# A change to a kernel

A Trainium2 kernel in raw Bass. Each change is traced through the code before it is run; then its result is given, and at the end why.

## The inputs

The reference program's inputs, by name, type and shape:

~~~text
L0_attn_hidden_states: float32 [32, 256, 128]
L0_attn_rel_pos: float32 [1]
L0_attn_Wq: float32 [128, 128]
L0_attn_Wk: float32 [128, 128]
L0_attn_Wv: float32 [128, 128]
L0_attn_Wo: float32 [128, 128]
L0_ffn_w_router: float32 [16, 128]
L0_ffn_gate_up_proj: float32 [16, 128, 512]
L0_ffn_down_proj: float32 [16, 256, 128]
L0_ffn_w_gate: float32 [256, 128]
L0_ffn_w_up: float32 [256, 128]
L0_ffn_w_down: float32 [128, 256]
L1_attn_Wq: float32 [128, 128]
L1_attn_bq: float32 [128]
L1_attn_Wk: float32 [128, 128]
L1_attn_bk: float32 [128]
L1_attn_Wv: float32 [128, 128]
L1_attn_bv: float32 [128]
L1_attn_Wo: float32 [128, 128]
L1_attn_bo: float32 [128]
L1_ffn_attention_mask: float32 [4, 1, 512, 512]
L1_ffn_position_ids: int32 [4, 512]
L1_ffn_router_w: float32 [128, 1]
L1_ffn_router_b: float32 [1]
L1_ffn_wq: float32 [128, 128]
L1_ffn_wk: float32 [128, 128]
L1_ffn_wv: float32 [128, 128]
L1_ffn_wo: float32 [128, 128]
L1_ffn_w1: float32 [128, 512]
L1_ffn_w2: float32 [512, 128]
L1_ffn_ln1: float32 [128]
L1_ffn_ln2: float32 [128]
~~~

## The kernel

This version passes the check below. Parts that the changes do not touch are left out, as marked.

~~~python
from contextlib import ExitStack
import numpy as np
import concourse.bass as bass
from concourse import mybir
F32 = mybir.dt.float32
BF16 = mybir.dt.bfloat16
I32 = mybir.dt.int32
U32 = mybir.dt.uint32
ALU = mybir.AluOpType
ACT = mybir.ActivationFunctionType
AX = mybir.AxisListType
P = 128
B, S, D = 32, 256, 128
TPS = S // P
NT = B * TPS
LN_EPS = 1e-5
RH, RD = 8, D // 8
RPAD = 32
RT = P // RPAD
# ... lines 20 to 27 stand in the diff
    engine.wait_ge(sem, count)
def after_apart(engine, sem, count, always):
    engine.wait_ge(*always)
    after(engine, sem, count)
def pipeline(engine, steps, n, first):
    def written(it):
        for step, lag in steps:
            if 0 <= it - lag < n:
                step(it - lag, (it - lag) % 2, (it - lag) // 2)
    for it in range(first):
        written(it)
    with engine.Fori(first // 2, n // 2) as k:
        for turn in range(2):
            for step, lag in steps:
                c = turn - lag
                step(k * 2 + c, c % 2, k + c // 2)
    for it in range(n, n + 1 + max(lag for _, lag in steps)):
        written(it)
FIRST = 8
X_PARTS = (1, 4, 8, B)
# ... lines 48 to 57 left out
    def sbuf(self, name, shape, dtype=F32):
        return self.ctx.enter_context(self.nc.sbuf_tensor(name, shape, dtype))
    def psum(self, name, shape, dtype=F32):
        return self.ctx.enter_context(self.nc.psum_tensor(name, shape, dtype))
    def sem(self, name):
        self.sems.append(self.nc.alloc_semaphore(name))
        return self.sems[-1]
def retention_phase(nc, w, keep):
    with Memory(nc) as m:
        x_sb, h2_all, h2T_all, logits_all = keep["x"], keep["h2"], keep["h2T"], keep["logits"]
        ident = keep["ident"]
# ... lines 69 to 71 left out
        wo = m.sbuf("r_wo", [P, D])
        router = m.sbuf("r_router", [P, NE])
        decay = m.sbuf("r_decay", [P, RH, P])
        q_decay = m.sbuf("r_q_decay", [P, P])
        q_scale = m.sbuf("r_q_scale", [P, PAR])
        k_decay = m.sbuf("r_k_decay", [P, D])
        own_head = m.sbuf("r_own_head", [P, D])
# ... lines 79 to 103 left out
        h2 = m.sbuf("r_h2", [P, 2, TPS, D])
        h2T = m.sbuf("r_h2T", [P, 2, S])
# ... lines 106 to 111 left out
        loaded_late = m.sem("r_loaded_late")
        x_loaded = [m.sem(f"r_x_loaded{i}") for i in range(len(X_PARTS))]
        zeroed = m.sem("r_zeroed")
# ... lines 115 to 144 left out
        h2_kept = m.sem("r_h2_kept")
        h2T_done = m.sem("r_h2T_done")
        h2T_copied = m.sem("r_h2T_copied")
# ... lines 148 to 158 stand in the diff
        @block.sync
        def _(sp):
            for part, end in enumerate(X_PARTS):
                tiles = slice(TPS * X_PARTS[part - 1] if part else 0, TPS * end)
                sp.dma_start(x_sb[:, tiles], w["x"][:, tiles]).then_inc(x_loaded[part], 16)
# ... lines 164 to 166 left out
                if part == 1:
                    for to, name in LATE_LOADS:
                        sp.dma_start(to[:], w[name]).then_inc(loaded_late, 16)
            sp.wait_ge(loaded, LOADED)
            sp.wait_ge(loaded_late, LOADED_LATE)
        @block.gpsimd
        def _(pool):
            nc.gpsimd.memset(half[:], -0.5).then_inc(zeroed, 1)
            nc.gpsimd.memset(eps[:], LN_EPS).then_inc(zeroed, 1)
            nc.gpsimd.memset(zeros[:], 0.0).then_inc(zeroed, 1)
            pool.wait_ge(zeroed, 3)
            def inv_std(s, p, mv, stats_done, ve, minus_mean, ve_done, rstd, rstd_done, shift, shift_done, used):
                after(pool, stats_done, s + 1)
                after(pool, rstd_done, s)
                nc.gpsimd.tensor_tensor(ve[:], mv[:, p, :, 1], eps[:], ALU.add).then_inc(ve_done, 1)
# ... lines 182 to 187 left out
                nc.gpsimd.tensor_tensor(shift[:, p], minus_mean[:], rstd[:, p], ALU.mult).then_inc(shift_done, 1)
            def inv_std1(s, p, r):
                inv_std(s, p, mv1, stats1_done, ve1, minus_mean1, ve1_done, rstd1, rstd1_done, shift1, shift1_done, h_done)
# ... lines 191 to 203 stand in the diff
            def decay_q(s, p, r):
                if isinstance(s, int) and s == 0:
                    pool.wait_ge(loaded_late, LOADED_LATE)
                after(pool, qT_copied, s + 1)
                after(pool, q_late_done, s)
                nc.gpsimd.tensor_tensor(q_sum[:], qT[:, p, 0, P:], qT[:, p, 1, P:], ALU.add).then_inc(q_sum_done, 1)
                after(pool, q_sum_done, s + 1)
                after(pool, oT_sum, s - 1)
                nc.gpsimd.tensor_tensor(q_late[:, p], q_sum[:], q_decay[:], ALU.mult).then_inc(q_late_done, 1)
            pipeline(pool, [(keep_h2, 6), (decay_q, 3), (inv_std1, 0), (keep_h2T, 6), (inv_std2, 4)], B, FIRST)
        @block.vector
        def _(dve):
# ... lines 216 to 236 left out
            def mask_state(s, p, r):
                after(dve, state_sum, s + 1)
                after(dve, oT_sum, s - 1)
                nc.vector.tensor_tensor(state[:, p], ps_kv[:, 3], own_head[:], ALU.mult).then_inc(state_done, 1)
            def decay_scores(tile):
                def step(s, p, r):
                    if isinstance(s, int) and s == 0 and tile == 0:
                        dve.wait_ge(loaded_late, LOADED_LATE)
# ... lines 245 to 250 left out
            def residual(s, p, r):
                after(dve, y_done, s + 1)
                tiles = x_sb[:, bass.ds(s * TPS, TPS), :]
                nc.vector.tensor_tensor(tiles, tiles, ps_tail[:, 0:S].rearrange("p (t d) -> p t d", t=TPS),
                                        ALU.add).then_inc(x1_done, 1)
# ... lines 256 to 267 left out
            pipeline(dve, [D_[0], D_[1], (mask_state, 3), (residual, 4), D_[2], (stats1_of, 0), (settle1, 0), D_[3],
                           (moments1, 0), (stats2_of, 4), (settle2, 4), (decayed_k, 2), (moments2, 4)], B, FIRST)
        @block.scalar
        def _(act):
# ... lines 272 to 280 stand in the diff
                                               bias=shift[:, p, t:t + 1], scale=rstd[:, p, t:t + 1])
                ins.then_inc(done, 1)
# ... lines 283 to 286 left out
            def norm2(s, p, r):
                after(act, shift2_done, s + 1)
                after(act, h2T_done, s - 1)
                after(act, h2_kept, s - 1)
                norm(s, p, h2, rstd2, shift2, h2_done)
            def copy_qkv(s, p, r):
                if isinstance(s, int) and s == 0:
                    act.wait_ge(loaded, LOADED)
                    act.wait_ge(zeroed, 5)
# ... lines 296 to 314 left out
            def copy_h2T(s, p, r):
# ... lines 316 to 318 left out
                nc.scalar.copy(h2T[:, p], ps_tail[:, 0:S]).then_inc(h2T_copied, 1)
            def copy_logits(s, p, r):
                after(act, logits_sum, s + 1)
                nc.scalar.copy(logits_all[:, bass.ds(s * TPS, TPS), :],
                               ps_tail[:, 0:TPS * NE].rearrange("p (t e) -> p t e", t=TPS)).then_inc(logits_kept, 1)
            pipeline(act, [(norm1, 1), (copy_oT, 4), (copy_h2T, 6), (norm2, 5), (copy_hT, 1), (copy_qkv, 2),
                           (copy_logits, 6), (prepare, 0)], B, FIRST)
            act.wait_ge(prepared, PREPARED)
        @block.tensor
        def _(pe):
# ... lines 329 to 351 left out
            def scores(s, p, r):
# ... lines 353 to 355 left out
                for c in range(TPS):
                    for tile in range(RT):
                        rows = slice(tile * RPAD, (tile + 1) * RPAD)
# ... lines 359 to 362 left out
            def sum_values(s, p, r):
# ... lines 364 to 370 left out
                for c in range(TPS):
                    for a in range(PAR):
                        for tile in range(RT):
                            rows = slice(tile * RPAD, (tile + 1) * RPAD)
# ... lines 375 to 403 left out
def constants():
# ... lines 405 to 407 left out
    decay = np.where(gap >= 0, gamma[:, None, None] ** np.maximum(gap, 0), 0.0).transpose(1, 0, 2)
    head = np.arange(D) // RD
    q_decay = gamma[head][:, None] ** (i[None, :] + 1)
    k_decay = gamma[head][None, :] ** (P - 1 - i[:, None])
    own = head[:, None] == head[None, :]
    q_scale = (head[:, None] % PAR == np.arange(PAR)[None, :]) * RD ** -0.5
    f = lambda a: np.ascontiguousarray(a, dtype=np.float32)
    return {"decay": f(decay), "q_decay": f(q_decay), "k_decay": f(k_decay), "own_head": f(own), "q_scale": f(q_scale),
            "ident": f(np.eye(P))}
def pad_heads(wo, size):
    groups = D // size * RPAD // P
    padded = np.zeros((groups, P // RPAD, RPAD, D), wo.dtype)
    padded[:, :, :size] = wo.reshape(groups, P // RPAD, size, D)
# ... lines 421 to 439 stand in the diff
        tile_no = m.sbuf("m_tile_no", [1, NX])
        shared_up = m.sbuf("m_shared_up", [P, 2, EB, P])
        w_down = m.sbuf("m_expert_down", [P, NE, EB, D])
        shared_down = m.sbuf("m_shared_down", [P, EB, D])
        best = m.sbuf("m_best", [P, NT])
        score = m.sbuf("m_score", [P, NT])
        first = m.sbuf("m_first", [P, NT])
        chosen = m.sbuf("m_chosen", [P, NT, NE])
        work = m.sbuf("m_work", [P, NT, NE])
        total = m.sbuf("m_total", [P, NE, NT])
        running = m.sbuf("m_running", [P, NE, NT])
        same = m.sbuf("m_same", [P, NE, NT])
        count_i = m.sbuf("m_count_i", [P, NE], I32)
        tiles_i = m.sbuf("m_tiles_i", [P, NE], I32)
        tiles = m.sbuf("m_tiles", [P, NE])
# ... lines 455 to 470 stand in the diff
        loaded = m.sem("m_loaded")
        down_loaded = m.sem("m_down_loaded")
# ... lines 473 to 477 left out
        counted = m.sem("m_counted")
        score_done = m.sem("m_score_done")
        slot_done = m.sem("m_slot_done")
# ... lines 481 to 486 stand in the diff
        down_done = m.sem("m_down_done")
        shared_added = m.sem("m_shared_added")
        xe_loaded = [m.sem(f"m_xe_loaded{i}") for i in range(2)]
# ... lines 490 to 497 left out
        ye_copied = m.sem("m_ye_copied")
        stored = [m.sem(f"m_stored{i}") for i in range(2)]
# ... lines 500 to 502 left out
        def _(sp):
            for to, name in ((before, "before"), (rank, "rank"), (tile_no, "tile_no"), (shared_up, "shared_up"),
# ... lines 505 to 507 left out
            for name, to in keep["late"].items():
                sp.dma_start(to[:], w[name]).then_inc(late_loaded, 16)
# ... lines 510 to 524 stand in the diff
            sp.wait_ge(late_loaded, 16 * len(keep["late"]))
        @block.gpsimd
        def _(pool):
            nc.gpsimd.memset(ones[:], 1.0).then_inc(tables, 1)
# ... lines 529 to 544 stand in the diff
            def chained(ins):
                steps[0] += 1
                ins.then_inc(chain, 1)
                dve.wait_ge(chain, steps[0])
            over_experts = lambda a: a.unsqueeze(2).to_broadcast([P, NT, NE])
            over_tiles = lambda a: a.unsqueeze(1).to_broadcast([P, NT, NE])
            nc.vector.tensor_reduce(best[:], logits[:], AX.X, ALU.max).then_inc(best_done, 1)
            dve.wait_ge(best_done, 1)
            dve.wait_ge(loaded, 16 * LOADS)
            chained(nc.vector.tensor_tensor(work[:], logits[:], over_experts(best[:]), ALU.is_equal))
            chained(nc.vector.tensor_tensor(work[:], work[:], over_tiles(rank[:]), ALU.mult))
            chained(nc.vector.tensor_reduce(first[:], work[:], AX.X, ALU.max))
# ... lines 557 to 564 left out
            flat = lambda a: a[:].rearrange("p e t -> p (e t)")
# ... lines 566 to 569 left out
            chained(nc.vector.tensor_tensor_scan(end[:], ones[:, 0:NE], tiles[:], 0.0, ALU.mult, ALU.add))
            chained(nc.vector.tensor_tensor(base[:], end[:], tiles[:], ALU.subtract))
            chained(nc.vector.tensor_scalar(base[:], base[:], float(P), None, ALU.mult))
            chained(nc.vector.tensor_tensor(running[:], running[:], total[:], ALU.subtract))
            chained(nc.vector.tensor_tensor(running[:], running[:], base[:].unsqueeze(2).to_broadcast([P, NE, NT]),
                                            ALU.add))
            for half in range(2):
                ts = slice(half * NT // 2, (half + 1) * NT // 2)
                ins = nc.vector.tensor_tensor(work[:, ts], bank[4 + half].rearrange("p (t e) -> p t e", e=NE),
                                              running[:, :, ts].rearrange("p e t -> p t e"), ALU.add)
            chained(ins)
            chained(nc.vector.tensor_tensor(work[:], work[:], chosen[:], ALU.mult))
            chained(nc.vector.tensor_reduce(slot_f[:], work[:], AX.X, ALU.add))
# ... lines 583 to 589 stand in the diff
                if not (isinstance(s, int) and s == 3):
                    return
                for half in range(2):
                    some = slice(half * NX // 2, (half + 1) * NX // 2)
                    reached = work[0:1, 0:NX // 2]
                    chained(nc.vector.tensor_tensor(reached, tile_no[:, some].unsqueeze(2).to_broadcast([1, NX // 2, NE]),
                                                    end[0:1].unsqueeze(1).to_broadcast([1, NX // 2, NE]), ALU.is_ge))
                    chained(nc.vector.tensor_reduce(expert_f[:, some], reached, AX.X, ALU.add))
                nc.vector.tensor_scalar(expert_i[:], expert_f[:], float(NE - 1), None, ALU.min).then_inc(expert_done, 1)
            def gated(s, p, r):
                after(dve, gate_done, s + 1)
                after(dve, down_done, s - 1)
                nc.vector.tensor_tensor(hidden[:, p], gate[:, p], bank[2 + p].rearrange("p (f s) -> p f s", f=EB),
                                        ALU.mult).then_inc(hidden_done, 1)
            def add_shared(s, p, r):
                after(dve, down_done, s + 1)
                some = x_sb[:, bass.ds(s * TPS, TPS), :]
                nc.vector.tensor_tensor(some, some, bank[4 + p][:, 0:S].rearrange("p (t d) -> p t d", t=TPS),
                                        ALU.add).then_inc(shared_added, 1)
            pipeline(dve, [(scale, 0), (gated, 1), (add_shared, 3), (find_experts, 0)], B, 4)
            def gated_e(t, p, r):
                after(dve, gate_e_done, t + 1)
                after(dve, hiddenT_done, t - 1)
                nc.vector.tensor_tensor(hidden_e[:, p], gate_e[:, p], banks[:, PAIR * p:PAIR * (p + 1), EF:], ALU.mult
                                        ).then_inc(hidden_e_done, 1)
            def copy_hiddenT(t, p, r):
                after(dve, hiddenT_done, t + 1)
# ... lines 617 to 623 stand in the diff
            nc.scalar.activation(score[:], best[:], ACT.Sigmoid).then_inc(score_done, 1)
            nc.scalar.preload_act_table(ACT.Silu)
            def gate_of(s, p, r):
                after(act, up_done, s + 1)
                after(act, hidden_done, s - 1)
                nc.scalar.activation(gate[:, p], bank[p].rearrange("p (f s) -> p f s", f=EB), ACT.Silu
                                     ).then_inc(gate_done, 1)
            pipeline(act, [(gate_of, 1)], B, 4)
            def copy_xeT(t, p, r):
                after(act, xeT_done, t + 1)
                after(act, up_e_done, t - 1)
                nc.scalar.copy(xeT[:, p], bank[6 + p][:, 0:PAIR * P].rearrange("p (j s) -> p j s", j=PAIR)).then_inc(xeT_copied, 1)
            def gate_of_e(t, p, r):
                after(act, up_e_done, t + 1)
                after(act, hidden_e_done, t - 1)
# ... lines 639 to 645 stand in the diff
        def _(pe):
            pe.wait_ge(loaded, 16 * LOADS)
            pe.wait_ge(tables, 2)
            pe.wait_ge(chosen_done, 1)
            for to, table in ((4, before), (6, ones)):
                for half in range(2):
                    ins = nc.tensor.matmul(bank[to + half], table[:], chosen[:, half * NT // 2:(half + 1) * NT // 2],
# ... lines 653 to 662 left out
            def down(s, p, r):
# ... lines 664 to 667 left out
                for t in range(TPS):
                    for f in range(EB):
                        ins = nc.tensor.matmul(bank[4 + p][:, t * D:(t + 1) * D], hidden[:, p, f, t * P:(t + 1) * P],
                                               shared_down[:, f], start=f == 0, stop=f == EB - 1)
                ins.then_inc(down_done, 1)
            pipeline(pe, [(up, 0), (down, 2)], B, 4)
            pe.wait_ge(shared_added, B)
            pe.wait_ge(expert_done, 1)
            pe.wait_ge(down_loaded, 16)
            def transpose_xe(t, p, r):
# ... lines 678 to 684 stand in the diff
                def step(t, p, r):
                    _, experts[use] = nc.values_load_multi_w_load_instructions(
                        expert_i[0:1, bass.ds(t * PAIR, PAIR)], engines=[mybir.EngineType.PE], min_val=0, max_val=NE - 1)
                return step
            def up_e(t, p, r):
# ... lines 690 to 692 left out
                for j in range(PAIR):
                    ins = nc.tensor.matmul(bank[PAIR * p + j], xeT[:, p, j], w_up[:, expert[j]], start=True, stop=True)
# ... lines 695 to 703 left out
            def down_e(t, p, r):
                expert = experts["down"]
                after(pe, hiddenT_copied, t + 1)
                after(pe, ye_copied, t)
                for j in range(PAIR):
                    for f in range(EB):
                        ins = nc.tensor.matmul(bank[5][:, j * D:(j + 1) * D], hiddenT_e[:, p, j, f],
                                               w_down[:, expert[j], f], start=f == 0, stop=f == EB - 1)
                ins.then_inc(ye_done, 1)
            pipeline(pe, [(read_experts("up"), 2), (read_experts("down"), 5), (up_e, 2), (transpose_xe, 1),
                           (transpose_hidden, 4), (down_e, 5)], NX // PAIR, 10)
def constants2():
# ... lines 716 to 722 stand in the diff
PARTS = 3
PAIRS = PARTS * PARTS
QK_ROWS = PAIRS * AD
EXP_ROWS = QK_ROWS + PARTS
UNIT = 4
M_UNITS = AH // UNIT * TPS
# ... lines 729 to 735 stand in the diff
def last_user(kind, slot, at):
    for back in range(1, 2 * M_UNITS + 1):
        i = at - back
        j = i % (2 * M_UNITS)
        if "me"[j % 2] == kind and SLOT_OF[kind, j // 2] == slot:
            return (0 if i >= 0 else 1), j // 2
    raise ValueError(slot)
def twice(half_factor, n):
    return n * half_factor * 2
def after_most(engine, sem, count, most):
    after(engine, sem, min(count, most) if isinstance(count, int) else count)
def attention_phase(nc, w, keep, out):
# ... lines 748 to 754 stand in the diff
        bq_scaled = m.sbuf("a_bq_scaled", [P, 1])
        ident_b = m.sbuf("a_ident_b", [P, P], BF16)
        zeros = m.sbuf("a_zeros", [P, 1])
# ... lines 758 to 795 left out
        w_tok = keep["w_tok"]
# ... lines 797 to 803 left out
        added = m.sem("a_added")
# ... lines 805 to 854 left out
        def _(sp):
# ... lines 856 to 859 left out
            def store_parts(s, p, r):
                slots = lambda half, first, end: part_dram[p, half, first:end].rearrange("a d h s -> (d h) a s")
                rows = lambda half: part[half * HH * AD:(half + 1) * HH * AD, p].rearrange("r w a s -> r (w a) s")
# ... lines 863 to 868 left out
                for half in range(HALVES):
                    sp.dma_start(slots(half, 0, 2 * PARTS), rows(half)).then_inc(part_stored[p][half], 16)
            def fill(half):
                def step(s, p, r):
                    after(sp, e_filled, ((s - 2) * 4 + 2 * half + 2) * (M_UNITS // 8) * 2)
                    after(sp, part_stored[p][half], twice(16, r + 1))
                    sp.dma_start(q_stack[0:QK_ROWS, p, half],
                                 part_dram[p, half, 0:PARTS].rearrange("a d h s -> (a d) (h s)").unsqueeze(1)
                                 .to_broadcast([PARTS * AD, PARTS, HH * S])).then_inc(filled[p][half], 16)
# ... lines 878 to 888 left out
            def store_x(s, p, r):
                after(sp, y_added, s + 1)
                sp.dma_start(by_token(keep["x_rows"], s), x_sb[:, bass.ds(s * TPS, TPS), :]).then_inc(x_stored[p], 16)
# ... lines 892 to 904 left out
        def _(pool):
# ... lines 906 to 908 left out
            nc.gpsimd.memset(ones_b[:], 1.0).then_inc(preset, 1)
            pool.wait_ge(preset, 4)
# ... lines 911 to 921 stand in the diff
                nc.gpsimd.tensor_tensor(some, some, bo[:].unsqueeze(1).to_broadcast([P, TPS, D]), ALU.add
                                        ).then_inc(biased, 1)
            def inv_std_of(s, p, stats_done, mv, ve, minus_mean, ve_done, rstd, rstd_done, shift, shift_done, used):
                after(pool, stats_done, s + 1)
                after(pool, rstd_done, s)
                nc.gpsimd.tensor_tensor(ve[:], mv[:, p, :, 1], eps[:], ALU.add).then_inc(ve_done, 1)
                after(pool, shift_done, s)
                nc.gpsimd.tensor_tensor(minus_mean[:], zeros[:].to_broadcast([P, TPS]), mv[:, p, :, 0], ALU.subtract
# ... lines 930 to 937 left out
            def inv_std3(s, p, r):
# ... lines 939 to 946 left out
            def split_qk(s, p, r):
# ... lines 948 to 953 left out
            def split_max(half):
                def step(s, p, r):
                    after(pool, m_read, M_UNITS * s + (half + 1) * M_UNITS // 2)
                    after(pool, maxT_done, HALVES * (s - 1) + half + 1)
                    split(max_step, 8 * s + 4 * half, neg_max[:, p, half], max_rest[:], max_part[:, half, :, 0],
                          max_part[:, half, :, 1], max_part[:, half, :, 2], [P, TPS, HH])
                return step
            def pad_v(s, p, r):
                after(pool, v_copied, s + 1)
                after(pool, o_done, AG * (s - 1))
                nc.gpsimd.tensor_tensor(v_pad[:, p, :, :, 0:AD].rearrange("p t h e -> p (t h) e"),
                                        v_tok[:, p].rearrange("p t (h e) -> p (t h) e", h=AH),
                                        zeros[:].unsqueeze(1).to_broadcast([P, TPS * AH, AD]), ALU.add
                                        ).then_inc(v_padded, 1)
            def weigh(s, p, r):
                after(pool, h3_done, s + 1)
                after(pool, w_done, s - 1)
                nc.gpsimd.tensor_tensor(product[:, p], h3[:, p], router[:].unsqueeze(1).to_broadcast([P, TPS, D]),
                                        ALU.mult).then_inc(product_done, 1)
# ... lines 973 to 982 stand in the diff
            nc.vector.memset(v_pad[:], 0.0).then_inc(preset_v, 1)
            dve.wait_ge(preset_v, 1)
            nc.vector.memset(v_pad[:, :, :, :, AD:AD + 1], 1.0).then_inc(preset_v, 1)
            dve.wait_ge(bias_sum, 1)
            nc.vector.tensor_tensor(bo[:], bo[:], ps_misc[:, 0:D], ALU.add)
            nc.vector.tensor_copy(ident_b[:], ident[:])
            nc.vector.tensor_scalar(bq_scaled[:], bq[:], SCALE, None, ALU.mult).then_inc(preset_v, 1)
            def given_added(s, p, r):
                after(dve, added, s + 1)
# ... lines 992 to 1021 left out
            def add_y(s, p, r):
                after(dve, biased, s + 1)
                after(dve, y_done, s + 1)
                some = x_sb[:, bass.ds(s * TPS, TPS), :]
# ... lines 1026 to 1038 left out
            def add_up(s, p, r):
                after(dve, product_done, s + 1)
                nc.vector.tensor_reduce(w_tok[:, bass.ds(s * TPS, TPS)], product[:, p], AX.X, ALU.add).then_inc(w_done, 1)
# ... lines 1042 to 1046 left out
        def _(act):
# ... lines 1048 to 1057 left out
            def norm(s, p, r):
                after(act, shift_done, s + 1)
                after(act, hT_done, s - 1)
                for t in range(TPS):
                    ins = nc.scalar.activation(h[:, p, t], x_sb[:, s * TPS + t, :], ACT.Identity,
                                               bias=shift[:, p, t:t + 1], scale=rstd[:, p, t:t + 1])
                ins.then_inc(h_done, 1)
            def copy_qk(s, p, r):
# ... lines 1066 to 1068 left out
                nc.scalar.activation(qk[:, p, 1], ps_misc[:, S:], ACT.Identity, bias=bk[:]).then_inc(qk_copied, 1)
# ... lines 1070 to 1091 left out
            def norm3(s, p, r):
                after(act, shift3_done, s + 1)
                after(act, out_done, s - 1)
                for t in range(TPS):
                    ins = nc.scalar.activation(h3[:, p, t], x_sb[:, s * TPS + t, :], ACT.Identity,
                                               bias=shift3[:, p, t:t + 1], scale=rstd3[:, p, t:t + 1])
# ... lines 1098 to 1103 left out
        def _(pe):
            nc.tensor.matmul(ps_misc[:, 0:D], bv[:], wo[:], start=True, stop=True).then_inc(bias_sum, 1)
            pe.wait_ge(preset_v, 3)
            pe.wait_ge(ones_in, 16 * 2 * HALVES)
            def free_slot(kind, j, s):
                slot, at = SLOT_OF[kind, j], 2 * j + (kind == "e")
# ... lines 1110 to 1154 left out
            TURNS = (("y", 6, y_added, 1, 0), ("max1", 4, maxT_copied, 2, 1), ("hT", 1, hT_copied, 1, 0),
# ... lines 1156 to 1158 left out
            def misc_free(name, s):
                at = [turn[0] for turn in TURNS].index(name)
# ... lines 1161 to 1227 left out
SEL = S // 8
GB = P // SEL
G = B // GB
HG = 4
# ... lines 1232 to 1245 left out
def routed_phase(nc, w, keep, out):
    with Memory(nc) as m:
        work, w_tok = keep["h2"], keep["w_tok"]
        ident = keep["ident"]
# ... lines 1250 to 1261 left out
        rows = m.sbuf("d_rows", [P, G], I32)
        row_ids_f = m.sbuf("d_row_ids_f", [P, G])
        rows_ids = m.sbuf("d_rows_ids", [P, G], I32)
# ... lines 1265 to 1271 stand in the diff
        mask_T = flat[:, half_flat + G * S:].rearrange("p (g c i) -> p g c i", g=G, c=TPS)
        hidden = flat[:, half_flat:].rearrange("p (f n) -> p f n", f=FB)
        mask = m.sbuf("d_mask", [P, G, SEL])
        pos = m.sbuf("d_pos", [P, G], I32)
# ... lines 1276 to 1347 left out
        scattered = m.sem("d_scattered")
        block = m.ctx.enter_context(nc.Block())
        halves = [slice(half * HG, (half + 1) * HG) for half in range(2)]
        K = SEL - 1
        def subtract_max(engine, half):
            some = prob[:, halves[half], :, 0:K]
            return engine.tensor_tensor(some, some, top_score[:, halves[half]].unsqueeze(3).to_broadcast([P, HG, AH, K]),
                                        ALU.subtract)
        def normalise(engine, half):
            some = prob[:, halves[half], :, 0:K]
# ... lines 1358 to 1371 left out
        def _(sp):
            for to, name in ((w1, "d_w1"), (w2, "d_w2")):
                sp.dma_start(to[:], w[name]).then_inc(loaded, 16)
            sp.wait_ge(scattered, 16 * G)
        @block.gpsimd
        def _(pool):
# ... lines 1378 to 1384 left out
            def gather(to, table, at, done):
                for g in range(G):
                    nc.gpsimd.indirect_dma_start(to(g), None, table, index(at, g)).then_inc(done, 16)
# ... lines 1388 to 1402 left out
            for g in range(G):
                pool.wait_ge(result_done, g // HG + 1)
                nc.gpsimd.indirect_dma_start(out, index(rows, g), square[:, g], None).then_inc(scattered, 16)
        @block.vector
        def _(dve):
# ... lines 1408 to 1424 left out
            v.tensor_tensor(spread_i[:], top_i[:].unsqueeze(1).to_broadcast([B, B, SEL]),
                            ident[0:B, 0:B].unsqueeze(2).to_broadcast([B, B, SEL]), ALU.mult).then_inc(top_done, 1)
# ... lines 1427 to 1445 left out
            v.tensor_scalar(ms[:], mv_sel[:, :, 1], LN_EPS, None, ALU.add).then_inc(ms_done, 1)
# ... lines 1447 to 1451 left out
            def mean_square(x):
                chained(v.tensor_tensor(square[:], x[:], x[:], ALU.mult))
                chained(v.tensor_reduce(ms[:], square[:], AX.X, ALU.add))
                v.tensor_scalar(ms[:], ms[:], 1.0 / D, RMS_EPS, ALU.mult, ALU.add).then_inc(ms_done, 1)
# ... lines 1456 to 1477 left out
            for half in range(2):
# ... lines 1479 to 1490 left out
                v.tensor_tensor(qk[:, gs], qk[:, gs], swapped[:, gs], ALU.add).then_inc(roped, 1)
# ... lines 1492 to 1523 left out
            v.tensor_tensor(x1[:], h_sel[:], ps[:, :, 0:D], ALU.add).then_inc(x1_done, 1)
# ... lines 1525 to 1530 left out
            for gs in halves:
# ... lines 1532 to 1534 left out
                v.tensor_tensor(square[:, gs], xn[:, gs], x_sel[:, gs], ALU.add).then_inc(result_done, 1)
        @block.scalar
        def _(act):
# ... lines 1538 to 1560 left out
            for half in range(2):
                act.wait_ge(less_max_dve if half else less_max, 1)
                some = prob[:, half * HG:(half + 1) * HG, :, 0:SEL - 1]
                nc.scalar.activation(some, some, ACT.Exp).then_inc(exp_done, 1)
# ... lines 1565 to 1577 left out
        def _(pe):
# ... lines 1579 to 1595 left out
            def transpose_xn(n, xn):
                pe.wait_ge(xn_done, n + 1)
                for g in range(G):
                    nc.tensor.transpose(ps[:, g, 0:P], xn[:, g], ident[:]).then_inc(xnT_done, 1)
# ... lines 1600 to 1660 left out
def constants4():
    f = lambda a: np.ascontiguousarray(a, dtype=np.float32)
    p, g = np.arange(P), np.arange(G)
    b = g[None, :] * GB + p[:, None] // SEL
    return {"d_own_head": f(p[:, None] // AD == np.arange(AH)), "d_row": f(b * S), "d_row_ids": f(np.minimum(b, IDS - 1) * S),
            "d_pick": f(np.arange(B)[:, None, None] == g[None, None, :] * GB + np.arange(GB)[None, :, None]),
            "d_real": f((p % SEL != SEL - 1)[:, None]), "d_column": f(p[:, None] + P * np.arange(TPS)),
            "d_inv": f(np.broadcast_to(1.0 / np.float32(10000.0) ** (np.arange(0, AD, 2, dtype=np.float32) / AD),
# ... lines 1669 to 1681 stand in the diff
        attention_phase(nc, w, keep, out)
        routed_phase(nc, w, keep, out)
def layouts(inputs):
# ... lines 1685 to 1688 left out
    on_all = lambda v: np.broadcast_to(v[None], (P,) + v.shape)
    w = {**constants(), **constants2(), **constants4(),
         "x": a0["hidden_states"].reshape(NT, P, D).transpose(1, 0, 2),
         "r_wq": a0["Wq"], "r_wk": a0["Wk"], "r_wv": a0["Wv"], "r_wo": a0["Wo"],
         "router": f0["w_router"].T, "eu": f0["gate_up_proj"].transpose(1, 0, 2),
         "ed": f0["down_proj"].reshape(NE, EB, P, D).transpose(2, 0, 1, 3),
# ... lines 1695 to 1718 left out
~~~

## The check

Each version is built for the chip and then run in the instruction-level simulator with its race detector on. The run must end, and the outputs must be finite and agree with the reference within bounds. A version can fail by a data race, a semaphore race, a deadlock, NaN or inf, wrong values, a read of memory that it has not written, or a refusal by the build. The simulator fills memory that was never written with NaN and refuses most reads of bytes that still belong to an earlier tile.

## Change 1, to the kernel above

~~~diff
--- before.py
+++ after.py
@@ -20,8 +20,9 @@
 PAR = RPAD // RD
 NE = 16
 EF = 256
-ZERO_DMA = 1024
+ZERO_TILES = 8
 NX = NT + NE
+W = D + 4
 def after(engine, sem, count):
     if isinstance(count, int) and count <= 0:
         return
@@ -148,11 +149,12 @@
         h2T_kept = m.sem("r_h2T_kept")
         logits_sum = m.sem("r_logits_sum")
         logits_kept = m.sem("r_logits_kept")
-        zero_rows = h2_all[:].rearrange("p t d -> p (t d)")[:, NT * D - ZERO_DMA:]
-        PREPARED = 16 * (1 + NX * D // ZERO_DMA)
+        ids = keep["ids"]
+        zero_rows = h2_all[:, NT - ZERO_TILES:, :]
+        PREPARED = 16 * (1 + NX // ZERO_TILES)
         prepared = m.sem("r_prepared")
         FIRST_LOADS = ((ident, "ident"), (wq, "r_wq"), (wk, "r_wk"), (wv, "r_wv"), (q_scale, "q_scale"), (k_decay, "k_decay"))
-        LATE_LOADS = ((decay, "decay"), (own_head, "own_head"), (q_decay, "q_decay"), (wo, "r_wo"), (router, "router"))
+        LATE_LOADS = ((ids, "ids"), (decay, "decay"), (own_head, "own_head"), (q_decay, "q_decay"), (wo, "r_wo"), (router, "router"))
         LOADED, LOADED_LATE = 16 * len(FIRST_LOADS), 16 * len(LATE_LOADS)
         v_own = lambda p, tiles: v_pad[:, p, tiles, :, 0:PAR * PAR:PAR * PAR - 1]
         block = m.ctx.enter_context(nc.Block())
@@ -191,13 +193,16 @@
                 if isinstance(s, int) and s == 0:
                     nc.gpsimd.memset(v_pad[:], 0.0).then_inc(zeroed, 1)
                     nc.gpsimd.memset(zero_rows, 0.0).then_inc(zeroed, 1)
+                    pool.wait_ge(zeroed, 5)
+                    pool.wait_ge(loaded_late, LOADED_LATE)
+                    nc.gpsimd.tensor_copy(zero_rows[:, :, D], ids[:, NT:NT + 1].to_broadcast([P, ZERO_TILES])).then_inc(zeroed, 1)
             def inv_std2(s, p, r):
                 inv_std(s, p, mv2, stats2_done, ve2, minus_mean2, ve2_done, rstd2, rstd2_done, shift2, shift2_done, h2_done)
             def keep_h2(s, p, r):
                 after(pool, h2_done, s + 1)
-                if isinstance(s, int) and s == B - ZERO_DMA // (TPS * D):
+                if isinstance(s, int) and s == B - ZERO_TILES // TPS:
                     pool.wait_ge(prepared, PREPARED)
-                nc.gpsimd.tensor_copy(h2_all[:, bass.ds(s * TPS, TPS), :], h2[:, p]).then_inc(h2_kept, 1)
+                nc.gpsimd.tensor_copy(h2_all[:, bass.ds(s * TPS, TPS), 0:D], h2[:, p]).then_inc(h2_kept, 1)
             def keep_h2T(s, p, r):
                 after(pool, h2T_copied, s + 1)
                 nc.gpsimd.tensor_copy(h2T_all[:, bass.ds(s * S, S)], h2T[:, p]).then_inc(h2T_kept, 1)
@@ -272,9 +277,10 @@
             def prepare(s, p, r):
                 if isinstance(s, int) and s == FIRST - 2:
                     nc.scalar.dma_start(keep["expert_up"][:], w["eu"]).then_inc(prepared, 16)
-                    sorted_rows = keep["sorted_in"].rearrange("(p r) d -> p (r d)", p=P)
-                    for at in range(0, NX * D, ZERO_DMA):
-                        nc.scalar.dma_start(sorted_rows[:, at:at + ZERO_DMA], zero_rows).then_inc(prepared, 16)
+                    act.wait_ge(zeroed, 6)
+                    sorted_rows = keep["sorted_in"].rearrange("(p r) d -> p r d", p=P)
+                    for at in range(0, NX, ZERO_TILES):
+                        nc.scalar.dma_start(sorted_rows[:, at:at + ZERO_TILES], zero_rows).then_inc(prepared, 16)
             def norm(s, p, h, rstd, shift, done):
                 for t in range(TPS):
                     ins = nc.scalar.activation(h[:, p, t], x_sb[:, s * TPS + t, :], ACT.Identity,
@@ -421,19 +427,14 @@
     return np.ascontiguousarray(padded.reshape(groups, P, D).transpose(1, 0, 2))
 EB = EF // P
 PAIR = 2
-GATHER_SIZES = (2, 2, 2, 4, 4, 4, 4, 6, 6, 6, 6, 6, 6, 6)
-GATHERS = [range(sum(GATHER_SIZES[:n]), sum(GATHER_SIZES[:n + 1])) for n in range(len(GATHER_SIZES))]
-assert sum(GATHER_SIZES) == NT
-def gather_tiles(nc, keep, n):
-    for t in GATHERS[n]:
-        nc.gpsimd.indirect_dma_start(keep["h2"][:, t, :], None, keep["sorted_out"],
-                                     bass.IndirectOffsetOnAxis(ap=keep["slot"][:, t:t + 1], axis=0)
-                                     ).then_inc(keep["gathered"][n], 16)
+LOAD_SIZES = (2, 2, 4, 8, 16, 32)
+Y_LOADS = [range(sum(LOAD_SIZES[:n]), sum(LOAD_SIZES[:n + 1])) for n in range(len(LOAD_SIZES))]
+assert sum(LOAD_SIZES) == NT
 def mixture_phase(nc, w, keep):
     with Memory(nc) as m:
         x_sb, h2_all, h2T_all, logits = keep["x"], keep["h2"], keep["h2T"], keep["logits"]
         ident, w_up = keep["ident"], keep["expert_up"]
-        sorted_in, sorted_out = keep["sorted_in"], keep["sorted_out"]
+        sorted_in, y_rows, ids = keep["sorted_in"], keep["y_rows"], keep["ids"]
         before = m.sbuf("m_before", [P, P])
         ones = m.sbuf("m_ones", [P, P])
         rank = m.sbuf("m_rank", [P, NE])
@@ -455,16 +456,17 @@
         end = m.sbuf("m_end", [P, NE])
         base = m.sbuf("m_base", [P, NE])
         slot_f = m.sbuf("m_slot_f", [P, NT])
-        slot = keep["slot"]
+        slot = m.sbuf("m_slot", [P, NT], I32)
+        token = m.sbuf("m_token", [P, NX], I32)
         expert_f = m.sbuf("m_expert_f", [1, NX])
         expert_i = m.sbuf("m_expert_i", [1, NX], I32)
         gate = m.sbuf("m_gate", [P, 2, EB, S])
         hidden = m.sbuf("m_hidden", [P, 2, EB, S])
-        xe = m.sbuf("m_xe", [P, 2, PAIR, D])
+        xe = m.sbuf("m_xe", [P, 2, PAIR, W])
         xeT = m.sbuf("m_xeT", [P, 2, PAIR, P])
         gate_e = m.sbuf("m_gate_e", [P, 2, PAIR, EF])
         hidden_e = m.sbuf("m_hidden_e", [P, 2, PAIR, EF])
-        hiddenT_e = m.sbuf("m_hiddenT_e", [P, 2, PAIR, EB, P])
+        hiddenT_e = same[:].rearrange("p e t -> p (e t)").rearrange("p (b j f s) -> p b j f s", b=2, j=PAIR, f=EB)
         ye = total[:].rearrange("p e t -> p (e t)")[:, 0:2 * PAIR * D].rearrange("p (b j d) -> p b j d", b=2, j=PAIR)
         banks = m.psum("m_banks", [P, 8, 512])
         bank = [banks[:, i] for i in range(8)]
@@ -481,6 +483,8 @@
         expert_done = m.sem("m_expert_done")
         scaled = m.sem("m_scaled")
         scattered = m.sem("m_scattered")
+        numbered = m.sem("m_numbered")
+        token_done = m.sem("m_token_done")
         up_done = m.sem("m_up_done")
         gate_done = m.sem("m_gate_done")
         hidden_done = m.sem("m_hidden_done")
@@ -510,15 +514,16 @@
             sp.wait_ge(scattered, 16 * NT)
             def load(t, p, r):
                 after(sp, xeT_done, t - 1)
+                after(sp, token_done, t - 1)
                 sp.dma_start(xe[:, p], sorted_in[bass.ds(t * PAIR * P, PAIR * P), :].rearrange("(j p) d -> p j d", p=P)
                              ).then_inc(xe_loaded[p], 16)
-            def store(t, p, r):
-                after(sp, ye_copied, t + 1)
-                sp.dma_start(sorted_out[bass.ds(t * PAIR * P, PAIR * P), :].rearrange("(j p) d -> p j d", p=P), ye[:, p]
-                             ).then_inc(stored[p], 16)
-            pipeline(sp, [(load, 2), (store, 8)], NX // PAIR, 10)
+            pipeline(sp, [(load, 2)], NX // PAIR, 4)
             for s in stored:
-                sp.wait_ge(s, 16 * NX // PAIR // 2)
+                sp.wait_ge(s, 16 * NX // 2)
+            by_tile = y_rows[0:NT * P, :].rearrange("(t p) d -> p t d", p=P)
+            for n, tiles in enumerate(Y_LOADS):
+                some = slice(tiles[0], tiles[-1] + 1)
+                sp.dma_start(h2_all[:, some, 0:D], by_tile[:, some]).then_inc(keep["y_loaded"][n], 16)
             for s in xe_loaded:
                 sp.wait_ge(s, 16 * NX // PAIR // 2)
             sp.wait_ge(loaded, 16 * LOADS)
@@ -529,16 +534,21 @@
             nc.gpsimd.memset(same[:], 1.0).then_inc(tables, 1)
             pool.wait_ge(tables, 2)
             nc.gpsimd.memset(same[:, :, 0:1], 0.0).then_inc(tables, 1)
+            nc.gpsimd.tensor_copy(h2_all[:, :, D:W], ids[:, 0:NT].unsqueeze(2).to_broadcast([P, NT, W - D])).then_inc(numbered, 1)
+            pool.wait_ge(numbered, 1)
             pool.wait_ge(slot_done, 1)
             for t in range(NT):
                 if t % TPS == 0:
                     pool.wait_ge(scaled, t // TPS + 1)
                 nc.gpsimd.indirect_dma_start(sorted_in, bass.IndirectOffsetOnAxis(ap=slot[:, t:t + 1], axis=0),
                                              h2_all[:, t, :], None).then_inc(scattered, 16)
-            pool.wait_ge(scattered, 16 * NT)
-            for s in stored:
-                pool.wait_ge(s, 16 * NX // PAIR // 2)
-            gather_tiles(nc, keep, 0)
+            for t in range(NX // PAIR):
+                pool.wait_ge(token_done, t + 1)
+                pool.wait_ge(ye_copied, t + 1)
+                for j in range(PAIR):
+                    at = PAIR * t + j
+                    nc.gpsimd.indirect_dma_start(y_rows, bass.IndirectOffsetOnAxis(ap=token[:, at:at + 1], axis=0),
+                                                 ye[:, t % 2, j], None).then_inc(stored[t % 2], 16)
         @block.vector
         def _(dve):
             steps = [0]
@@ -583,7 +593,7 @@
             nc.vector.tensor_copy(slot[:], slot_f[:]).then_inc(slot_done, 1)
             dve.wait_ge(score_done, 1)
             def scale(s, p, r):
-                some = h2_all[:, bass.ds(s * TPS, TPS), :]
+                some = h2_all[:, bass.ds(s * TPS, TPS), 0:D]
                 nc.vector.tensor_tensor(some, some, score[:, bass.ds(s * TPS, TPS)].unsqueeze(2)
                                         .to_broadcast([P, TPS, D]), ALU.mult).then_inc(scaled, 1)
             def find_experts(s, p, r):
@@ -617,7 +627,10 @@
                 after(dve, ye_done, t - 1)
                 nc.vector.tensor_copy(hiddenT_e[:, p], bank[4].rearrange("p (j f s) -> p j f s", j=PAIR, f=EB)
                                       ).then_inc(hiddenT_copied, 1)
-            pipeline(dve, [(gated_e, 2), (copy_hiddenT, 3)], NX // PAIR, 10)
+            def token_of_row(t, p, r):
+                after(dve, xe_loaded[p], 16 * (r + 1))
+                nc.vector.tensor_copy(token[:, bass.ds(t * PAIR, PAIR)], xe[:, p, :, D]).then_inc(token_done, 1)
+            pipeline(dve, [(gated_e, 2), (copy_hiddenT, 3), (token_of_row, 1)], NX // PAIR, 10)
         @block.scalar
         def _(act):
             act.wait_ge(best_done, 1)
@@ -639,7 +652,7 @@
                 nc.scalar.activation(gate_e[:, p], banks[:, PAIR * p:PAIR * (p + 1), 0:EF], ACT.Silu).then_inc(gate_e_done, 1)
             def copy_ye(t, p, r):
                 after(act, ye_done, t + 1)
-                after(act, stored[p], 16 * r)
+                after(act, stored[p], 32 * r)
                 nc.scalar.copy(ye[:, p], bank[5][:, 0:PAIR * D].rearrange("p (j d) -> p j d", j=PAIR)).then_inc(ye_copied, 1)
             pipeline(act, [(copy_xeT, 2), (copy_ye, 6), (gate_of_e, 2)], NX // PAIR, 10)
         @block.tensor
@@ -678,7 +691,7 @@
                 after(pe, xe_loaded[p], 16 * (r + 1))
                 after(pe, xeT_copied, t - 1)
                 for j in range(PAIR):
-                    ins = nc.tensor.transpose(bank[6 + p][:, j * P:(j + 1) * P], xe[:, p, j], ident[:])
+                    ins = nc.tensor.transpose(bank[6 + p][:, j * P:(j + 1) * P], xe[:, p, j, 0:D], ident[:])
                 ins.then_inc(xeT_done, 1)
             experts = {}
             def read_experts(use):
@@ -716,7 +729,7 @@
     i = np.arange(P)
     f = lambda a: np.ascontiguousarray(a, dtype=np.float32)
     return {"before": f(i[:, None] < i[None, :]), "rank": f(np.broadcast_to(NE - np.arange(NE), (P, NE))),
-            "tile_no": f(np.arange(NX)[None, :])}
+            "tile_no": f(np.arange(NX)[None, :]), "ids": f(np.arange(NT + 1)[None, :] * P + i[:, None])}
 AH, AD = 16, D // 16
 HALVES = 2
 HH = AH // HALVES
@@ -729,7 +742,7 @@
 PT_RING = 4
 APAD = 32
 AG = AH // 4
-ROUNDS = 14
+ROUNDS = 10
 SLOT_OF = {}
 for _i in range(2 * M_UNITS):
     SLOT_OF["me"[_i % 2], _i // 2] = 1 if _i == 2 * M_UNITS - 1 else _i % 3
@@ -748,7 +761,7 @@
     with Memory(nc) as m:
         x_sb, given = keep["x"], keep["h2"]
         ident = keep["ident"]
-        gathered = keep["gathered"]
+        y_loaded = keep["y_loaded"]
         late = keep["late"]
         wq, wk, wv, wo = late["a_wq"], late["a_wk"], late["a_wv"], late["a_wo"]
         bq, bk, bv, bo, router = late["a_bq"], late["a_bk"], late["a_bv"], late["a_bo"], late["d_rw"]
@@ -911,11 +924,11 @@
             pool.wait_ge(preset_v, 3)
             def add_given(s, p, r):
                 if isinstance(s, int) and s < ROUNDS:
-                    for n, tiles in enumerate(GATHERS):
+                    for n, tiles in enumerate(Y_LOADS):
                         if s * TPS <= tiles[-1] and (tiles[0] < (s + 1) * TPS or s == ROUNDS - 1):
-                            pool.wait_ge(gathered[n], 16 * len(tiles))
+                            pool.wait_ge(y_loaded[n], 16)
                 some = x_sb[:, bass.ds(s * TPS, TPS), :]
-                nc.gpsimd.tensor_tensor(some, some, given[:, bass.ds(s * TPS, TPS), :], ALU.add).then_inc(added, 1)
+                nc.gpsimd.tensor_tensor(some, some, given[:, bass.ds(s * TPS, TPS), 0:D], ALU.add).then_inc(added, 1)
             def bias(s, p, r):
                 after(pool, h_done, s + 1)
                 some = x_sb[:, bass.ds(s * TPS, TPS), :]
@@ -973,10 +986,7 @@
                 after(pool, out_stored[p], 16 * r)
                 nc.gpsimd.tensor_tensor(x_plus_h[:, p], x_sb[:, bass.ds(s * TPS, TPS), :], h3[:, p], ALU.add
                                         ).then_inc(out_done, 1)
-            def gather_more(s, p, r):
-                if isinstance(s, int) and s + 1 < len(GATHERS):
-                    gather_tiles(nc, keep, s + 1)
-            pipeline(pool, [(gather_more, 0), (split_max(1), 4), (add_given, 0), (split_qk, 2), (bias, 2), (inv_std3, 7),
+            pipeline(pool, [(split_max(1), 4), (add_given, 0), (split_qk, 2), (bias, 2), (inv_std3, 7),
                            (pad_v, 3), (split_max(0), 3), (inv_std, 0), (weigh, 7)], B, ROUNDS)
         @block.vector
         def _(dve):
@@ -1265,7 +1275,7 @@
         w_sel = m.sbuf("d_w_sel", [P, G])
         coef = m.sbuf("d_coef", [P, G])
         one_hot = m.sbuf("d_one_hot", [P, TPS, B * SEL])
-        flat = work[:].rearrange("p t d -> p (t d)")
+        flat = work[:].rearrange("p t w -> p (t w)")[:, 0:NT * D]
         half_flat = NT * D // 2
         prob = flat[:, 0:half_flat].rearrange("p (g h j) -> p g h j", g=G, h=AH)
         mask_rows = flat[:, half_flat:half_flat + G * S].rearrange("p (g s) -> p g s", g=G)
@@ -1669,13 +1679,14 @@
                                        (P, AD // 2)))}
 def two_layers(nc, w, out):
     with Memory(nc) as m:
-        internal = lambda name, rows: nc.dram_tensor(name, (rows, D), F32, kind="Internal").ap()
-        keep = {"x": m.sbuf("x", [P, NT, D]), "h2": m.sbuf("h2", [P, NT, D]), "ident": m.sbuf("ident", [P, P]),
-                "w_tok": m.sbuf("w_tok", [P, NT]), "slot": m.sbuf("slot", [P, NT], I32), "gathered": [m.sem(f"gathered{n}") for n in range(len(GATHERS))], "x_rows": internal("x_rows", NT * P),
-                "sorted_in": internal("sorted_in", NX * P), "sorted_out": internal("sorted_out", NX * P)}
+        internal = lambda name, rows, width: nc.dram_tensor(name, (rows, width), F32, kind="Internal").ap()
+        keep = {"x": m.sbuf("x", [P, NT, D]), "h2": m.sbuf("h2", [P, NT, W]), "ident": m.sbuf("ident", [P, P]),
+                "w_tok": m.sbuf("w_tok", [P, NT]), "y_loaded": [m.sem(f"y_loaded{n}") for n in range(len(Y_LOADS))],
+                "x_rows": internal("x_rows", NT * P, D), "sorted_in": internal("sorted_in", NX * P, W),
+                "y_rows": internal("y_rows", NT * P + P, D)}
         keep["late"] = {name: m.sbuf(name, shape) for name, shape in LATE.items()}
         with Memory(nc) as early:
-            keep.update(h2T=early.sbuf("h2T", [P, B * S]), logits=early.sbuf("logits", [P, NT, NE]),
+            keep.update(h2T=early.sbuf("h2T", [P, B * S]), ids=early.sbuf("ids", [P, NT + 1]), logits=early.sbuf("logits", [P, NT, NE]),
                         expert_up=early.sbuf("expert_up", [P, NE, 2 * EF]))
             retention_phase(nc, w, keep)
             mixture_phase(nc, w, keep)
~~~

### Trace

1. Hunks in order.
 - Constants: `ZERO_TILES = 8`, `W = D + 4` = 132. NT = 64 and NX = 80.
 - Retention: `zero_rows` becomes tiles 56..63 of `h2_all`, 132 wide; `PREPARED` = 16*(1+10) = 176; `ids` joins `LATE_LOADS`.
 - Pool: two new waits and a copy that takes `zeroed` to 6; `keep_h2` writes columns 0:D.
 - Act `prepare`: waits `zeroed` 6 and issues ten DMAs into `sorted_in`.
 - Mixture: gathers become `LOAD_SIZES`; `slot` is local; `token` is new; `xe` is W wide; `hiddenT_e` aliases `same`; `numbered` and `token_done` are new.
 - Sp: no stores; `load` waits `token_done`; the `y_rows` loads sit at the end.
 - Pool: scatters 80 tiles of `ye` into `y_rows`.
 - Dve: `scale` uses 0:D; `token_of_row` is added. Act: `stored` counts by 32. PE: transposes 0:D.
 - Attention: `y_loaded` waits, `ROUNDS` 10, `gather_more` gone. Routed: `flat` is cut to NT*D. Top level: shapes and names.

2. Who writes the padding rows? Pool issues `memset(zero_rows, 0.0)` as the fifth `zeroed` increment, executes `pool.wait_ge(zeroed, 5)`, then writes column D with `ids[:, NT:NT+1]` = 8192+p. The cores work on their own partitions, and the explicit wait covers the write after the memset. `ids` arrives under `loaded_late`, now 16*6 = 96, waited in full. Sp issues those loads at part 1 without any printed wait on pool, so the wait cannot hold up its own producer. Act waits 6 before its DMAs; `copy_qkv` needing 5 is still met.

3. Does `keep_h2` overwrite the DMA source too early? The guard is s == 32 - 4 = 28, tile 56. With lag 6 this is it = 34, in the unrolled tail (32..38), so s is a Python int and `PREPARED` is waited. The ten DMAs cover r = 0..79 in eights, each 8*132 elements both sides. 16+160 = 176 matches.

4. Are all row words written before the scatter? Pool writes `h2_all[:, :, D:W]` from `ids[:, 0:NT]` with shape [128,64,4], then waits `numbered` 1. Dve's `scale` touches only 0:D, so the two concurrent writers hit disjoint bytes. The scatter waits `scaled` per two tiles. `ids` lives in `early`, which spans both phases. Token t*128+p is exact in fp32.

5. Pairs through `xe`, 40 of them. `load(t)` waits `xeT_done` and `token_done` of t-1, so pair t-2 has left slot t%2 for both readers. For t = 2 the count is 1; for t = 39 it is 38. Sp's `first` is 4: loads 0 and 1 are unrolled, the loop gives 2..37, the tail 38 and 39. Each `xe_loaded[p]` has one DMA in flight, since the next is issued after both consumers passed their waits.

6. Can `token_of_row`, last in dve's turn, close a cycle? At turn k dve does gated(k-2), copy_hiddenT(k-3), token(k-1). copy_hiddenT(k-3) needs PE turn k+1, which follows transpose_xe(k), which needs load k, which needs token(k-2). That was done at dve turn k-1. At k = 10 it is token 8, done in turn 9. The chain goes backwards only, so no deadlock arises here.

7. `ye` and `stored`. Pool scatters pair t after `ye_copied` t+1 and `token_done` t+1, two DMAs of 16 on `stored[t % 2]`. Act overwrites slot p for t = 2r+p after 32*r, exactly the earlier r pairs; pair t's own DMAs cannot contribute, as they follow that copy. PE's `ye_done` never depends on a later pair than act's turn. The end count is 20*32 = 640 = 16*80//2, which sp waits on both.

8. `hiddenT_e` aliases `same`: 1024 floats each, 2*2*2*128. The scan that presumably reads `same` is left out, but dve is the later writer and its printed chain waits for each `chained` step before these copies. PE reads only after `hiddenT_copied`. The old 4 KiB buffer disappears; additions there are about 1.7 KB. Retention and attention grow by about 1 KB or less; their totals cannot be formed.

9. Scatter targets: are the indices of `y_rows` in range and unique? The largest is 8192+127 = 8319 of 8320 rows. Each real token has one slot, hence one write. Padding rows differ: `sorted_in` row q gets 8192 + q//80. Rows 9984..10111 of tile 78 name 8316..8318; tile 79 names 8318..8319. So row 8318 is written by many lanes of one DMA and, if those tiles hold padding only, by two DMAs with no wait between. 2048 of 10240 rows are always padding over 128 ids, so repeats are certain.

10. What do those repeats do? The Trainium skill's DMA page says of a repeated index that one writer's data lands, and that nothing orders two DMAs across engines. The reader is `y_rows[0:NT * P, :]`, rows 0..8191, so no dump row is ever read: values are untouched. In the strict sense it is an unordered write over write in DRAM. Whether the race detector resolves runtime row indices is not shown; the 64 scatters into `sorted_in`, likewise unordered, have disjoint real rows and do not settle it. This stays open as the main risk.

11. Return load. Sp has waited `scattered` 16*64 and both `stored` totals, so no DMA still reads `h2_all` and every `y_rows` row below 8192 has landed. Six loads fill tiles 0..63 columns 0:D, one semaphore each, kept at top level so it survives the phase. `scale` finished before the scatters it released.

12. Attention waits. Ranges are 0-1, 2-3, 4-7, 8-15, 16-31, 32-63. s = 0 waits n=0; s = 2 and 3 wait n=2; s = 8 waits n=4; s = 9 (18 <= 31, 18 <= 63, last round) waits n=4 and 5. Every later s is covered in pool order. `ROUNDS` 10 is even and exceeds pool's largest lag, 7, so pool's loop counts start at s = 3 and stay positive. The removed gathers took only their own waits with them.

13. Operands. Column reads `xe[:, p, :, D]` give [128,2] into I32 `token[:, 2t:2t+2]`. Pool touches SBUF only. PE takes a 128-wide slice. `flat` keeps NT*D words of a contiguous per-partition buffer. All are element-aligned.

14. Weighing. Counts, slots, shapes and reuse close. The riskiest new access is the scatter of padding rows into shared dump rows; for values it is closed by `by_tile = y_rows[0:NT * P, :]`, while a detector that resolves indices could still call it a data race. A space refusal is a smaller risk. The forecast is a pass, with the race the likeliest failure.

Verdict before the run: it passes the check (chance of passing: 66 in 100).

### Result

The version failed with a data race.

~~~text
RaceCondition: Single-core race (core 0)
WRITE(y_rows) without proper synchronization with prior op WRITE(y_rows) that updates m_stored0 to 592, but this WRITE only waited on m_stored0 >= 576 since its last clear or decrement (64 increments before that are not counted). Both are SDMA packets (numbered per (queue, engine) ring, over the whole run, in the order their producers registered them): prior is packets on SWDGE queue 0 (qPoolDynamic) engines 8,9,10,11,12,13,14,15 (#136 on engine 0); current is packets on SWDGE queue 0 (qPoolDynamic) engines 0,1,2,3 (#137 on engine 0): the two DMAs spray these bytes over their engines different [cut]
Prior Instruction I-2563 :  PL DMACopy out=[dt.float32@y_rows_set:[[128, 8320], [1, 128]]] in=[dt.float32@m_total_set:[[1024, 128], [1, 128]], dt.int32@m_token_set+72:[[80, 128], [1, 1]], R[Pool_last_index_2561]] queue=qPoolDynamic mode=Copy oob_is_err=True cce_op=AluOpType.bypass single_packet=False ant_dge_precooked=False  update:S[m_stored0]+=16
Current Instruction I-2566 :  PL DMACopy out=[dt.float32@y_rows_set:[[128, 8320], [1, 128]]] in=[dt.float32@m_total_set+128:[[1024, 128], [1, 128]], dt.int32@m_token_set+73:[[80, 128], [1, 1]], R[Pool_last_index_2564]] queue=qPoolDynamic mode=Copy oob_is_err=True cce_op=AluOpType.bypass single_packet=False ant_dge_precooked=False  update:S[m_stored0]+=16
~~~

## Trying a fix

Steps 9 and 10 found it. Offsets +72 and +73 are pair 36's scatters: the prior raises `m_stored0` to 592, the current has only 576 = 32*18 behind it. Both tiles' padding can name row 8308. The spray text is cut. Tiles in flight need distinct dump rows.

~~~diff
--- before.py
+++ after.py
@@ -196,5 +196,5 @@
                     pool.wait_ge(zeroed, 5)
                     pool.wait_ge(loaded_late, LOADED_LATE)
-                    nc.gpsimd.tensor_copy(zero_rows[:, :, D], ids[:, NT:NT + 1].to_broadcast([P, ZERO_TILES])).then_inc(zeroed, 1)
+                    nc.gpsimd.tensor_copy(zero_rows[:, :, D], ids[:, NT:NT + ZERO_TILES]).then_inc(zeroed, 1)
             def inv_std2(s, p, r):
                 inv_std(s, p, mv2, stats2_done, ve2, minus_mean2, ve2_done, rstd2, rstd2_done, shift2, shift2_done, h2_done)
@@ -279,5 +279,5 @@
                     nc.scalar.dma_start(keep["expert_up"][:], w["eu"]).then_inc(prepared, 16)
                     act.wait_ge(zeroed, 6)
-                    sorted_rows = keep["sorted_in"].rearrange("(p r) d -> p r d", p=P)
+                    sorted_rows = keep["sorted_in"].rearrange("(r p) d -> p r d", p=P)
                     for at in range(0, NX, ZERO_TILES):
                         nc.scalar.dma_start(sorted_rows[:, at:at + ZERO_TILES], zero_rows).then_inc(prepared, 16)
@@ -730,5 +730,5 @@
     f = lambda a: np.ascontiguousarray(a, dtype=np.float32)
     return {"before": f(i[:, None] < i[None, :]), "rank": f(np.broadcast_to(NE - np.arange(NE), (P, NE))),
-            "tile_no": f(np.arange(NX)[None, :]), "ids": f(np.arange(NT + 1)[None, :] * P + i[:, None])}
+            "tile_no": f(np.arange(NX)[None, :]), "ids": f(np.arange(NT + ZERO_TILES)[None, :] * P + i[:, None])}
 AH, AD = 16, D // 16
 HALVES = 2
@@ -1684,8 +1684,8 @@
                 "w_tok": m.sbuf("w_tok", [P, NT]), "y_loaded": [m.sem(f"y_loaded{n}") for n in range(len(Y_LOADS))],
                 "x_rows": internal("x_rows", NT * P, D), "sorted_in": internal("sorted_in", NX * P, W),
-                "y_rows": internal("y_rows", NT * P + P, D)}
+                "y_rows": internal("y_rows", NT * P + ZERO_TILES * P, D)}
         keep["late"] = {name: m.sbuf(name, shape) for name, shape in LATE.items()}
         with Memory(nc) as early:
-            keep.update(h2T=early.sbuf("h2T", [P, B * S]), ids=early.sbuf("ids", [P, NT + 1]), logits=early.sbuf("logits", [P, NT, NE]),
+            keep.update(h2T=early.sbuf("h2T", [P, B * S]), ids=early.sbuf("ids", [P, NT + ZERO_TILES]), logits=early.sbuf("logits", [P, NT, NE]),
                         expert_up=early.sbuf("expert_up", [P, NE, 2 * EF]))
             retention_phase(nc, w, keep)
~~~

Padding lane p of tile r now names 8192 + 128*(r % 8) + p, unique within a DMA and over eight consecutive tiles. Through `ye_copied`, pair t follows the full `stored` count of pair t-2, so at most four tiles are unordered. The largest index is 9215 of 9216 rows. `ids` grows by 28 bytes per partition, and the zeroing DMAs break into 528-byte runs. A later hidden fault in attention or routing is the main risk; a pass is likelier. Chance of passing: 83 in 100.

The patched version passed the check.

The pass confirms the fault in the named rows: scatters of neighbouring tiles still run unordered, now into distinct rows, and no wait was added, so the patch cures the collision. It was not run on a chip. Repeats inside one DMA go too, which the run does not test separately. Given up are the contiguous runs of the zeroing DMAs and 896 more dump rows. The overlap of the scatters stays.

## Why change 1 failed

Rule (the message, and the Trainium skill's DMA page on two DMAs through one engine): two DMAs that write the same bytes are not ordered by going through one queue, a completion wait between them does order them, and the check reports an unordered pair whether or not anyone reads the bytes. Before the change, `store` wrote each pair to its own rows of `sorted_out`.

On a chip (not run) the values would stand: only dump rows collide, and `y_rows[0:NT * P, :]` never reads them. Only the checker objects.

The trace in hindsight. The slip is in step 14's forecast. Step 9 had reached the collision, and step 10 said that whether the detector resolves runtime row indices "is not shown"; step 14 named the race as the likeliest failure and still forecast a pass, and for this row its only ground was that nothing reads it. The check lists a data race as a failure in its own right, and two unordered writes to the same bytes are one.

The 64 `sorted_in` scatters, also issued with no wait on `scattered` between them, spoke only against a detector that takes the whole tensor as written and the DMAs of one queue as unordered. What remained was one that follows rows, one that counts the DMAs of one queue as ordered, or one that ignores indirect writes; step 14 gave no ground for either of the last two. The failing run and the pass of the patched version leave the first.

Steps 3, 7 and 12, with the counts 176 and 640 and the load ranges, hold.

To carry over. When an indirect scatter sends unwanted rows to a dump area, compute the target rows of all scatters that no wait orders against each other; a shared row is a race for this checker even if it is never read.
